# A change to a kernel

A Trainium2 kernel in Tile for eight cores. Each change is traced through the code before it is run; then its result is given, and at the end why.

## The inputs

From the reference program:

~~~python
kernel_name = 'mk_decoder_postln_d1_seqx_r8_0d24fe'
~~~

The reference program's inputs, by name, type and shape, before any split over the cores:

~~~text
x: bfloat16 [16, 100, 128]
ctx_1024: bfloat16 [16, 1444, 128]
L0_attn_Wh: bfloat16 [128, 128]
L0_attn_bh: bfloat16 [128]
L0_attn_Wq: bfloat16 [128, 128]
L0_attn_bq: bfloat16 [128]
L0_attn_Wk: bfloat16 [128, 128]
L0_attn_bk: bfloat16 [128]
L0_attn_Wv: bfloat16 [128, 128]
L0_attn_bv: bfloat16 [128]
L0_attn_beta: bfloat16 [128]
L0_attn_ln_w: bfloat16 [128]
L0_attn_ln_b: bfloat16 [128]
L0_attn_Wo: bfloat16 [128, 128]
L0_attn_bo: bfloat16 [128]
L0_xattn_qln_g: bfloat16 [128]
L0_xattn_qln_b: bfloat16 [128]
L0_xattn_kvln_g: bfloat16 [128]
L0_xattn_kvln_b: bfloat16 [128]
L0_xattn_Wq: bfloat16 [128, 128]
L0_xattn_Wk: bfloat16 [128, 128]
L0_xattn_Wv: bfloat16 [128, 128]
L0_xattn_Wg: bfloat16 [128, 128]
L0_xattn_bg: bfloat16 [128]
L0_xattn_Wo: bfloat16 [128, 128]
L0_ffn_Wr: bfloat16 [128, 8]
L0_ffn_Wg: bfloat16 [8, 128, 512]
L0_ffn_Wu: bfloat16 [8, 128, 512]
L0_ffn_Wd: bfloat16 [8, 512, 128]
~~~

## The kernel

This version passes the check below. Lines that stand in the diff are not repeated here, as marked.

~~~python
import math
import numpy as np
import ml_dtypes
import concourse.tile as tile
from concourse import bass, mybir
N_CORES = 8
NB = 2
NQ = 100
C = 128
NH = 16
KEYS = 1444
NT = 11
REM = KEYS - NT * 128
NE = 8
HID = 512
EPS = 1e-5
DEPTH_SCALE = 1.0 / math.sqrt(12)
F32 = mybir.dt.float32
BF16 = mybir.dt.bfloat16
ALU = mybir.AluOpType
# ... lines 21 to 29 stand in the diff
    j = np.arange(128)
# ... lines 31 to 42 stand in the diff
    return {"x": (ax, None, None), "ctx_1024": (ax, None, None)}
def kernel(tc, ins, outs):
    nc = tc.nc
    x, ctx, out = ins["x"], ins["ctx_1024"], outs[0]
    V, S, G, T = nc.vector, nc.scalar, nc.gpsimd, nc.tensor
    consts_d = nc.inline_tensor(_consts())
    from contextlib import ExitStack
# ... lines 50 to 56 stand in the diff
        def col(name):
            return ins[name][:].unsqueeze(1)
        xs = cp.tile([NQ, NB, C], BF16, name="xs")
        nc.sync.dma_start(out=xs[:], in_=x[:, :, :].rearrange("b n c -> n b c"))
        cst = cp.tile([128, C_END], BF16, name="cst")
# ... lines 62 to 110 stand in the diff
        wu = cp.tile([128, NE, HID], BF16, name="wu")
# ... lines 112 to 175 stand in the diff
            V.tensor_mul(at[:].rearrange("p (m h) -> p m h", h=NH),
                         p3[0:NQ, 0:128].rearrange("p (m h) -> p m h", h=NH),
# ... lines 178 to 380 stand in the diff
            cc.remote_dma_broadcast_einops(every[:], mine[:].rearrange("p b c -> p (b c)"), remote_sem=recv,
                                           repeat="R p f -> S p R f")
            cc.wait_inc(recv, 16, acquire=[every[:]])
        nc.sync.dma_start(out=out[:, :, :].rearrange("(r b) n c -> n r b c", b=NB),
                          in_=every[:].rearrange("p r (b c) -> p r b c", b=NB))
~~~

## The check

Each version is built for the chip and then run in the instruction-level simulator with its race detector on. The run must end, and the outputs must be finite and agree with the reference within bounds. A version can fail by a data race, a semaphore race, a deadlock, NaN or inf, wrong values, a read of memory that it has not written, or a refusal by the build. The simulator fills memory that was never written with NaN and refuses most reads of bytes that still belong to an earlier tile. Tile gives a tile its slot at its first write; tiles of one tag take their slots in the order in which the code first writes them, while other ready work may be reordered; a deadlock over slots is found when the kernel is built.

## Change 1, to the kernel above

~~~diff
--- before.py
+++ after.py
@@ -21,9 +21,8 @@
 ACT = mybir.ActivationFunctionType
 C_ID = 0
 C_M144 = 128
-C_SEL = C_M144 + 144
-C_QM = C_SEL + 144
-C_END = C_QM + 4
+C_HM = C_M144 + 144
+C_END = C_HM + 4
 def _consts():
     a = np.zeros((128, C_END), np.float32)
     a[:, C_ID:C_ID + 128] = np.eye(128)
@@ -31,12 +30,7 @@
     a[:, C_M144:C_M144 + 128] = (j[:, None] % NH) == (j[None, :] % NH)
     a[:, C_M144 + 128:C_M144 + 144] = (j[:, None] % NH) == np.arange(NH)[None, :]
     for i in range(4):
-        off = 9 * i if i < 3 else 0
-        for g in range(4):
-            for e in range(9):
-                a[32 * g + off + e, C_SEL + 36 * i + 9 * g + e] = 1.0
-    for i in range(4):
-        a[:, C_QM + i] = ((j % 32) // 8) == i
+        a[:, C_HM + i] = ((j % 32) // 8) == i
     return a.astype(ml_dtypes.bfloat16)
 def input_shard_spec():
     ax = ("core_a", "core_b", "hbm")
@@ -50,7 +44,7 @@
     with ExitStack() as es:
         cp = es.enter_context(tc.sbuf_pool(name="cp", bufs=1))
         wk = es.enter_context(tc.sbuf_pool(name="wk", bufs=2))
-        pp = es.enter_context(tc.sbuf_pool(name="pp", bufs=3))
+        pp = es.enter_context(tc.sbuf_pool(name="pp", bufs=4))
         ps = es.enter_context(tc.psum_pool(name="ps", bufs=2))
         def row(name):
             return ins[name][:].unsqueeze(0)
@@ -62,49 +56,46 @@
         S.dma_start(out=cst[:], in_=consts_d[:])
         ident = cst[:, C_ID:C_ID + 128]
         m144 = cst[:, C_M144:C_M144 + 144]
-        qmask = cst[:, C_QM:C_QM + 4]
+        hmask = cst[:, C_HM:C_HM + 4]
+        brow = cp.tile([1, 7, 128], BF16, name="brow")
+        BK, BQ, BV, BH, BETA, BO, BG = range(7)
+        for i, nm in enumerate(["attn_bk", "attn_bq", "attn_bv", "attn_bh", "attn_beta"]):
+            G.dma_start(out=brow[:, i, :], in_=row("L0_" + nm))
         wkvh = cp.tile([128, 3, 128], BF16, name="wkvh")
-        nc.sync.dma_start(out=wkvh[:, 0, :], in_=ins["L0_attn_Wk"][:, :])
-        S.dma_start(out=wkvh[:, 1, :], in_=ins["L0_attn_Wv"][:, :])
         wq = cp.tile([128, 128], BF16, name="wq")
-        nc.sync.dma_start(out=wq[:], in_=ins["L0_attn_Wq"][:, :])
-        S.dma_start(out=wkvh[:, 2, :], in_=ins["L0_attn_Wh"][:, :])
-        brow = cp.tile([2, 3, 128], BF16, name="brow")
-        G.memset(brow[:], 0.0)
-        bo_row = cp.tile([1, 128], BF16, name="bo_row")
-        bg_row = cp.tile([1, 128], BF16, name="bg_row")
-        bq_col = cp.tile([128, 1], BF16, name="bq_col")
-        G.dma_start(out=brow[0:1, 0, :], in_=row("L0_attn_bk"))
-        G.dma_start(out=brow[0:1, 1, :], in_=row("L0_attn_bv"))
-        G.dma_start(out=brow[0:1, 2, :], in_=row("L0_attn_bh"))
-        G.dma_start(out=brow[1:2, 2, :], in_=row("L0_attn_beta"))
-        G.dma_start(out=bq_col[:], in_=col("L0_attn_bq"))
+        xw = cp.tile([128, 5, 128], BF16, name="xw")
+        XQ, XK, XV, XG, XO = range(5)
         cx = cp.tile([128, 23, C], BF16, name="cx")
-        G.memset(cx[:, 11, :], 0.0)
-        groups = [(0, 4), (4, 4), (8, 3), (11, 1), (12, 4), (16, 4), (20, 3)]
+        wo = cp.tile([128, 128], BF16, name="wo")
+        lnw_b = cp.tile([NQ, 128], BF16, name="lnw_b")
+        lnb_b = cp.tile([NQ, 128], BF16, name="lnb_b")
+        lncol = cp.tile([128, 4], BF16, name="lncol")
         def load_ctx(b, t0, n, eng):
             s0 = 12 * b + t0
             eng.dma_start(out=cx[:, s0:s0 + n, :],
                           in_=ctx[b, 128 * t0:128 * (t0 + n), :].rearrange("(p t) d -> p t d", t=n))
+        V.memset(cx[:, 11, :], 0.0)
+        nc.sync.dma_start(out=wkvh[:, 0, :], in_=ins["L0_attn_Wk"][:, :])
+        nc.sync.dma_start(out=wq[:], in_=ins["L0_attn_Wq"][:, :])
+        nc.sync.dma_start(out=wkvh[:, 1, :], in_=ins["L0_attn_Wv"][:, :])
         load_ctx(0, 0, 4, nc.sync)
-        lnw_b = cp.tile([NQ, 128], BF16, name="lnw_b")
-        lnb_b = cp.tile([NQ, 128], BF16, name="lnb_b")
-        S.dma_start(out=lnw_b[:], in_=ins["L0_attn_ln_w"][:].partition_broadcast(NQ))
-        S.dma_start(out=lnb_b[:], in_=ins["L0_attn_ln_b"][:].partition_broadcast(NQ))
-        wo = cp.tile([128, 128], BF16, name="wo")
-        nc.sync.dma_start(out=wo[:], in_=ins["L0_attn_Wo"][:, :])
-        G.dma_start(out=bo_row[:], in_=row("L0_attn_bo"))
-        wraw = cp.tile([128, 5, 128], BF16, name="wraw")
-        for i, nm in enumerate(["Wq", "Wk", "Wv", "Wg", "Wo"]):
-            nc.sync.dma_start(out=wraw[:, i, :], in_=ins["L0_xattn_" + nm][:, :])
-        lncol = cp.tile([128, 4], BF16, name="lncol")
+        nc.sync.dma_start(out=wkvh[:, 2, :], in_=ins["L0_attn_Wh"][:, :])
+        nc.sync.dma_start(out=lnw_b[:], in_=ins["L0_attn_ln_w"][:].partition_broadcast(NQ))
+        nc.sync.dma_start(out=lnb_b[:], in_=ins["L0_attn_ln_b"][:].partition_broadcast(NQ))
+        nc.sync.dma_start(out=xw[:, XK, :], in_=ins["L0_xattn_Wk"][:, :])
+        nc.sync.dma_start(out=xw[:, XQ, :], in_=ins["L0_xattn_Wq"][:, :])
+        nc.sync.dma_start(out=xw[:, XV, :], in_=ins["L0_xattn_Wv"][:, :])
         for i, nm in enumerate(["kvln_g", "kvln_b", "qln_g", "qln_b"]):
             G.dma_start(out=lncol[:, i:i + 1], in_=col("L0_xattn_" + nm))
+        G.dma_start(out=brow[:, BO, :], in_=row("L0_attn_bo"))
+        G.dma_start(out=brow[:, BG, :], in_=row("L0_xattn_bg"))
+        nc.sync.dma_start(out=wo[:], in_=ins["L0_attn_Wo"][:, :])
         load_ctx(0, 4, 7, nc.sync)
+        nc.sync.dma_start(out=xw[:, XG, :], in_=ins["L0_xattn_Wg"][:, :])
+        nc.sync.dma_start(out=xw[:, XO, :], in_=ins["L0_xattn_Wo"][:, :])
         nc.sync.dma_start(out=cx[0:REM, 11, :], in_=ctx[0, 128 * NT:KEYS, :])
         nc.sync.dma_start(out=cx[64:64 + REM, 11, :], in_=ctx[1, 128 * NT:KEYS, :])
         load_ctx(1, 0, 11, nc.sync)
-        G.dma_start(out=bg_row[:], in_=row("L0_xattn_bg"))
         wr = cp.tile([128, NE], BF16, name="wr")
         nc.sync.dma_start(out=wr[:], in_=ins["L0_ffn_Wr"][:, :])
         wg = cp.tile([128, NE, HID], BF16, name="wg")
@@ -112,64 +103,67 @@
         wd = cp.tile([128, NE, HID], BF16, name="wd")
         for h in range(2):
             e = slice(4 * h, 4 * h + 4)
-            nc.sync.dma_start(out=wg[:, e, :], in_=ins["L0_ffn_Wg"][e, :, :].rearrange("e c h -> c e h"))
-            nc.sync.dma_start(out=wu[:, e, :], in_=ins["L0_ffn_Wu"][e, :, :].rearrange("e c h -> c e h"))
-            nc.sync.dma_start(out=wd[:, e, :], in_=ins["L0_ffn_Wd"][e, :, :].rearrange("e (p t) c -> p e (t c)", t=4))
-        ones2 = cp.tile([2, 128], BF16, name="ones2")
-        G.memset(ones2[:], 1.0)
-        neghalf = cp.tile([128, 8], F32, name="neghalf")
-        G.memset(neghalf[:], -0.5)
-        vext = cp.tile([128, 23, 4, 64], BF16, name="vext")
-        G.memset(vext[:], 0.0)
-        G.memset(vext[:, :, :, 0:36].rearrange("p t j (i e) -> p t j i e", e=9)[:, :, :, :, 8], 1.0)
-        kT = cp.tile([128, 23, 128], BF16, name="kT")
-        def psm():
-            return ps.tile([128, 512], F32, name="mm", tag="mm")
+            nc.sync.dma_start(out=wg[:, e, :], in_=ins["L0_ffn_Wg"][e].rearrange("e c h -> c e h"))
+            nc.sync.dma_start(out=wu[:, e, :], in_=ins["L0_ffn_Wu"][e].rearrange("e c h -> c e h"))
+            nc.sync.dma_start(out=wd[:, e, :].rearrange("p e (t c) -> p e t c", t=4),
+                              in_=ins["L0_ffn_Wd"][e].rearrange("e (p t) c -> p e t c", t=4))
+        ones = cp.tile([1, 2 * NQ], BF16, name="ones")
+        V.memset(ones[:], 1.0)
+        vo = cp.tile([NQ, NB, 144], BF16, name="vo")
+        V.memset(vo[:, :, 128:144], 1.0)
+        tw = cp.tile([1, 2], F32, name="tw")
+        S.activation(tw[:, 0:1], ones[:, 0:1], ACT.Sigmoid)
+        vext = cp.tile([128, 23, NH, 9], BF16, name="vext")
+        G.memset(vext[:, :, :, 8], 1.0)
+        xhT = cp.tile([128, 23, 128], BF16, name="xhT")
+        def psm(nm="mm", shape=(128, 512), dt=F32):
+            return ps.tile(list(shape), dt, name=nm, tag="mm", bufs=3)
         def pss():
             return ps.tile([128, 2, 512], F32, name="ss", tag="ss")
-        wT = cp.tile([128, 5, 128], BF16, name="wT")
-        def weight_T():
-            pt = ps.tile([128, 5, 128], BF16, name="wTp", tag="mm")
-            for i in range(5):
-                T.transpose(pt[:, i, :], wraw[:, i, :], ident)
-            S.copy(out=wT[:], in_=pt[:])
         def bn(src, nm):
             st = wk.tile([NQ, 6], F32, name="st" + nm)
             mv = wk.tile([NQ, 2], F32, name="mv" + nm)
             V.bn_stats(st[:], src)
             V.bn_aggr(mv[:], st[:])
             return mv
-        def rsqrt(dst, src, n):
-            G.tensor_tensor(out=dst, in0=src, in1=neghalf[0:src.shape[0], 0:n], op=ALU.pow)
+        def rsqrt(dst, var, eps):
+            G.tensor_scalar(dst, var, eps, -0.5, op0=ALU.add, op1=ALU.pow)
+        ptx = psm("xTp", (128, NB, NQ), BF16)
+        for b in range(NB):
+            T.transpose(ptx[:, b, :], xs[:, b, :], ident[0:NQ, 0:NQ])
+        xT = cp.tile([128, NB, NQ], BF16, name="xT")
+        V.tensor_copy(xT[:], ptx[:])
+        pkv = pss()
+        pq = psm("pq")
+        for b in range(NB):
+            T.matmul(pkv[0:NQ, b, 0:128], lhsT=ones[:, 0:NQ], rhs=brow[:, BK, :], start=True, stop=False)
+            T.matmul(pkv[0:NQ, b, 0:128], lhsT=xT[:, b, :], rhs=wkvh[:, 0, :], start=False, stop=True)
+        T.matmul(pq[:, 0:200], lhsT=brow[:, BQ, :], rhs=ones[:], start=True, stop=False)
+        T.matmul(pq[:, 0:200], lhsT=wq[:], rhs=xT[:].rearrange("c b q -> c (b q)"), start=False, stop=True)
+        ks = cp.tile([NQ, NB, 128], BF16, name="ks")
+        S.activation(ks[:], pkv[0:NQ, :, 0:128], ACT.Sigmoid)
+        qT = cp.tile([128, NB, NQ], BF16, name="qT")
+        S.activation(qT[:].rearrange("c b q -> c (b q)"), pq[:, 0:200], ACT.Sigmoid)
+        S.activation(tw[:, 1:2], ks[0:1, 0, 0:1], ACT.Exp)
+        pvh = pss()
+        for b in range(NB):
+            T.matmul(pvh[0:NQ, b, 0:128], lhsT=ones[:, 0:NQ], rhs=brow[:, BV, :], start=True, stop=False)
+            T.matmul(pvh[0:NQ, b, 0:128], lhsT=xT[:, b, :], rhs=wkvh[:, 1, :], start=False, stop=True)
+        V.tensor_copy(vo[:, :, 0:128], pvh[0:NQ, :, 0:128])
+        for b in range(NB):
+            T.matmul(pvh[0:NQ, b, 128:256], lhsT=ones[:, 0:NQ], rhs=brow[:, BH, :], start=True, stop=False)
+            T.matmul(pvh[0:NQ, b, 128:256], lhsT=ones[:, 0:NQ], rhs=brow[:, BETA, :], start=False, stop=False)
+            T.matmul(pvh[0:NQ, b, 128:256], lhsT=xT[:, b, :], rhs=wkvh[:, 2, :], start=False, stop=True)
+        hw = cp.tile([NQ, NB, 128], F32, name="hw")
+        hb = cp.tile([NQ, NB, 128], F32, name="hb")
         def phase_a(b):
             xb = xs[:, b, :]
-            pt = ps.tile([128, NQ], BF16, name="xTp", tag="mm")
-            T.transpose(pt[:], xb, ident[0:NQ, 0:NQ])
-            xT = wk.tile([128, NQ], BF16, name="xT")
-            V.tensor_copy(xT[:], pt[:])
-            pa = pss()
-            kvh = pa[0:NQ, 0, 0:384]
-            T.matmul(kvh, lhsT=xT[:], rhs=wkvh[:].rearrange("c a j -> c (a j)"), start=True, stop=False)
-            T.matmul(kvh, lhsT=ones2[:, 0:NQ], rhs=brow[:].rearrange("c a j -> c (a j)"), start=False, stop=True)
-            qp = pa[:, 1, 0:NQ]
-            T.matmul(qp, lhsT=wq[:], rhs=xT[:], start=True, stop=True)
-            ks = wk.tile([NQ, 128], BF16, name="ks")
-            S.activation(ks[:], pa[0:NQ, 0, 0:128], ACT.Sigmoid)
-            qT = wk.tile([128, NQ], BF16, name="qTa")
-            S.activation(qT[:], qp, ACT.Sigmoid, bias=bq_col[:])
-            vo = wk.tile([NQ, 144], BF16, name="vo")
-            G.memset(vo[:, 128:144], 1.0)
-            V.tensor_copy(vo[:, 0:128], pa[0:NQ, 0, 128:256])
-            hw = wk.tile([NQ, 128], F32, name="hw")
-            V.tensor_mul(hw[:], pa[0:NQ, 0, 256:384], lnw_b[:])
-            hb = wk.tile([NQ, 128], F32, name="hb")
-            V.tensor_mul(hb[:], pa[0:NQ, 0, 256:384], lnb_b[:])
             p2 = psm()
-            T.matmul(p2[:, 0:144], lhsT=ks[:], rhs=vo[:], start=True, stop=True)
+            T.matmul(p2[:, 0:144], lhsT=ks[:, b, :], rhs=vo[:, b, :], start=True, stop=True)
             M = wk.tile([128, 144], BF16, name="M")
             V.tensor_mul(M[:], p2[:, 0:144], m144)
             p3 = psm()
-            T.matmul(p3[0:NQ, 0:144], lhsT=qT[:], rhs=M[:], start=True, stop=True)
+            T.matmul(p3[0:NQ, 0:144], lhsT=qT[:, b, :], rhs=M[:], start=True, stop=True)
             r = wk.tile([NQ, 16], F32, name="rden")
             V.reciprocal(r[:], p3[0:NQ, 128:144])
             at = wk.tile([NQ, 128], F32, name="at")
@@ -178,203 +172,271 @@
                          r[:].unsqueeze(1).to_broadcast([NQ, 8, NH]))
             mv = bn(at[:], "a")
             rs = wk.tile([NQ, 1], F32, name="rsa")
-            ve = wk.tile([NQ, 1], F32, name="vea")
-            V.tensor_scalar_add(ve[:], mv[:, 1:2], EPS)
-            rsqrt(rs[:], ve[:], 1)
-            V.scalar_tensor_tensor(at[:], in0=at[:], scalar=mv[:, 0:1], in1=hw[:], op0=ALU.subtract, op1=ALU.mult)
+            rsqrt(rs[:], mv[:, 1:2], EPS)
+            V.scalar_tensor_tensor(at[:], in0=at[:], scalar=mv[:, 0:1], in1=hw[:, b, :],
+                                   op0=ALU.subtract, op1=ALU.mult)
             gt = wk.tile([NQ, 128], BF16, name="gt")
-            V.scalar_tensor_tensor(gt[:], in0=at[:], scalar=rs[:], in1=hb[:], op0=ALU.mult, op1=ALU.add)
-            pg = ps.tile([128, NQ], BF16, name="gTp", tag="mm")
+            V.scalar_tensor_tensor(gt[:], in0=at[:], scalar=rs[:], in1=hb[:, b, :], op0=ALU.mult, op1=ALU.add)
+            pg = psm("gTp", (128, NQ), BF16)
             T.transpose(pg[:], gt[:], ident[0:NQ, 0:NQ])
             gT = wk.tile([128, NQ], BF16, name="gT")
             V.tensor_copy(gT[:], pg[:])
             p4 = psm()
-            T.matmul(p4[0:NQ, 0:128], lhsT=gT[:], rhs=wo[:], start=True, stop=False)
-            T.matmul(p4[0:NQ, 0:128], lhsT=ones2[0:1, 0:NQ], rhs=bo_row[:], start=False, stop=True)
+            T.matmul(p4[0:NQ, 0:128], lhsT=ones[:, 0:NQ], rhs=brow[:, BO, :], start=True, stop=False)
+            T.matmul(p4[0:NQ, 0:128], lhsT=gT[:], rhs=wo[:], start=False, stop=True)
             y = wk.tile([NQ, 128], F32, name="ya")
             V.scalar_tensor_tensor(y[:], in0=p4[0:NQ, 0:128], scalar=0.0, in1=xb, op0=ALU.max, op1=ALU.add)
             mv = bn(y[:], "b")
-            v2 = wk.tile([NQ, 2], F32, name="v2")
-            V.tensor_scalar(v2[:, 0:1], mv[:, 1:2], 1.0 + EPS, EPS * EPS, op0=ALU.mult, op1=ALU.add)
-            V.tensor_scalar_add(v2[:, 1:2], mv[:, 1:2], EPS)
             r2 = wk.tile([NQ, 2], F32, name="r2")
-            rsqrt(r2[:], v2[:], 2)
+            rsqrt(r2[:, 0:1], mv[:, 1:2], EPS * EPS / (1.0 + EPS))
+            rsqrt(r2[:, 1:2], mv[:, 1:2], EPS)
             z = wk.tile([NQ, 128], BF16, name="z")
             V.tensor_scalar(z[:], y[:], mv[:, 0:1], r2[:, 0:1], op0=ALU.subtract, op1=ALU.mult)
-            x1 = wk.tile([NQ, 128], F32, name="x1")
-            pz = ps.tile([128, NQ], BF16, name="zTp", tag="mm")
+            pz = psm("zTp", (128, NQ), BF16)
             T.transpose(pz[:], z[:], ident[0:NQ, 0:NQ])
             qn = wk.tile([128, NQ], BF16, name="qn")
-            V.tensor_scalar(qn[:], pz[:], lncol[:, 2:3], lncol[:, 3:4], op0=ALU.mult, op1=ALU.add)
-            p5 = psm()
-            T.matmul(p5[:, 0:NQ], lhsT=wT[:, 0, :], rhs=qn[:], start=True, stop=True)
-            qbd = wk.tile([128, 4, NQ], BF16, name="qbd")
-            V.tensor_mul(qbd[:], p5[:, 0:NQ].unsqueeze(1).to_broadcast([128, 4, NQ]),
-                         qmask.unsqueeze(2).to_broadcast([128, 4, NQ]))
+            V.tensor_scalar(qn[:], pz[:], qg[:], lncol[:, 3:4], op0=ALU.mult, op1=ALU.add)
+            return y, mv, r2, qn
+        def make_u(b, qn):
+            U = cp.tile([128, NH * NQ], BF16, name="U%d" % b)
+            for g in range(4):
+                if b == 0:
+                    if g % 2 == 0:
+                        u2 = pss()
+                    up = u2[:, g % 2, :]
+                else:
+                    up = psm()[:]
+                for i in range(4):
+                    T.matmul(up[:, NQ * i:NQ * i + NQ], lhsT=A[:, g, 128 * i:128 * i + 128], rhs=qn[:],
+                             start=True, stop=True)
+                dst = U[:, 400 * g:400 * g + 400]
+                if b == 0 and g % 2 == 0:
+                    S.copy(out=dst, in_=up[:, 0:400])
+                else:
+                    V.tensor_copy(dst, up[:, 0:400])
+            return U
+        def phase_b(b, y, mv, r2, qn):
+            x1 = cp.tile([NQ, 128], F32, name="x1_%d" % b)
             V.tensor_scalar(x1[:], y[:], mv[:, 0:1], r2[:, 1:2], op0=ALU.subtract, op1=ALU.mult)
             p6 = psm()
-            T.matmul(p6[0:NQ, 0:128], lhsT=qn[:], rhs=wT[:, 3, :], start=True, stop=False)
-            T.matmul(p6[0:NQ, 0:128], lhsT=ones2[0:1, 0:NQ], rhs=bg_row[:], start=False, stop=True)
-            gate = wk.tile([NQ, 128], F32, name="gate")
+            T.matmul(p6[0:NQ, 0:128], lhsT=ones[:, 0:NQ], rhs=brow[:, BG, :], start=True, stop=False)
+            T.matmul(p6[0:NQ, 0:128], lhsT=qn[:], rhs=wT[:, 1, :], start=False, stop=True)
+            gate = cp.tile([NQ, 128], F32, name="gate%d" % b)
             S.activation(gate[:], p6[0:NQ, 0:128], ACT.Tanh, scale=0.5)
             G.tensor_scalar(gate[:], gate[:], 1.0, 0.5, op0=ALU.add, op1=ALU.mult)
-            return x1, qbd, gate
+            return x1, gate
+        groups = [(0, 4), (4, 4), (8, 4), (12, 4), (16, 4), (20, 3)]
         def prep(gi):
             t0, n = groups[gi]
             st = wk.tile([128, 4, 6], F32, name="cst6")
             mv = wk.tile([128, 4, 2], F32, name="cmv")
+            rs = wk.tile([128, 4], F32, name="crs")
             for t in range(n):
                 V.bn_stats(st[:, t, :], cx[:, t0 + t, :])
                 V.bn_aggr(mv[:, t, :], st[:, t, :])
-            ve = wk.tile([128, 4], F32, name="cve")
-            V.tensor_scalar_add(ve[:, 0:n], mv[:, 0:n, 1], EPS)
-            rs = wk.tile([128, 4], F32, name="crs")
-            rsqrt(rs[:, 0:n], ve[:, 0:n], n)
+            rsqrt(rs[:, 0:n], mv[:, 0:n, 1], EPS)
             xh = wk.tile([128, 4, 128], BF16, name="xh")
             for t in range(n):
                 V.tensor_scalar(xh[:, t, :], cx[:, t0 + t, :], mv[:, t, 0:1], rs[:, t:t + 1],
                                 op0=ALU.subtract, op1=ALU.mult)
-            pt = ps.tile([128, 4, 128], BF16, name="xhTp", tag="mm")
+            pt = psm("xhTp", (128, 4, 128), BF16)
             for t in range(n):
                 T.transpose(pt[:, t, :], xh[:, t, :], ident)
-            xhT = wk.tile([128, 4, 128], BF16, name="xhT")
-            V.tensor_scalar(xhT[:, 0:n, :], pt[:, 0:n, :], lncol[:, 0:1], lncol[:, 1:2], op0=ALU.mult, op1=ALU.add)
-            pk = psm()
-            T.matmul(pk[:, 0:128 * n], lhsT=wT[:, 1, :], rhs=xhT[:, 0:n, :].rearrange("p t k -> p (t k)"),
-                     start=True, stop=True)
-            V.tensor_copy(kT[:, t0:t0 + n, :].rearrange("p t k -> p (t k)"), pk[:, 0:128 * n])
+            V.tensor_scalar(xhT[:, t0:t0 + n, :], pt[:, 0:n, :], lncol[:, 0:1], lncol[:, 1:2],
+                            op0=ALU.mult, op1=ALU.add)
+        def vproj(gi):
+            t0, n = groups[gi]
             pv = psm()
             for t in range(n):
-                T.matmul(pv[:, 128 * t:128 * t + 128], lhsT=xhT[:, t, :], rhs=wT[:, 2, :], start=True, stop=True)
-            for t in range(n):
-                V.tensor_copy(
-                    vext[:, t0 + t, :, 0:36].rearrange("p j (i e) -> p i j e", e=9)[:, :, :, 0:8],
-                    pv[:, 128 * t:128 * t + 128].rearrange("p (i j e) -> p i j e", i=4, j=4))
+                T.matmul(pv[:, 128 * t:128 * t + 128], lhsT=xhT[:, t0 + t, :], rhs=wT[:, 0, :], start=True, stop=True)
+            V.tensor_copy(vext[:, t0:t0 + n, :, 0:8],
+                          pv[:, 0:128 * n].rearrange("p (t h e) -> p t h e", h=NH, e=8))
         SC = 1.0 / math.sqrt(8.0)
-        def att_tile(slot, parts, acc):
-            P = pp.tile([128, NH, NQ], BF16, name="P")
+        HALF = 8 * NQ
+        def score(slot, half, parts):
+            P = pp.tile([128, HALF + 28], BF16, name="P")
+            G.memset(P[:, HALF:HALF + 28], 0.0)
             rows = parts[-1][1] + parts[-1][2]
-            for half in range(2):
-                sp = pss()
-                for g2 in range(2):
-                    g = 2 * half + g2
-                    for (b, k0, kn, kv, first, last) in parts:
-                        T.matmul(sp[k0:k0 + kn, g2, 0:400], lhsT=kT[32 * g:32 * g + 32, slot, k0:k0 + kn],
-                                 rhs=qbds[b][32 * g:32 * g + 32, :, :].rearrange("p i q -> p (i q)"),
-                                 start=True, stop=True, tile_position=(32 * g, k0))
-                S.activation(P[0:rows, 8 * half:8 * half + 8, :].rearrange("p (g i) q -> p g (i q)", g=2),
-                             sp[0:rows, :, 0:400], ACT.Exp, scale=SC)
+            sp = pss()
+            for g2 in range(2):
+                c0 = HALF * half + 400 * g2
+                for (b, k0, kn, kv, first, last) in parts:
+                    T.matmul(sp[k0:k0 + kn, g2, 0:400], lhsT=xhT[:, slot, k0:k0 + kn],
+                             rhs=Us[b][:, c0:c0 + 400], start=True, stop=True, tile_position=(0, k0))
+            S.activation(P[0:rows, 0:HALF].rearrange("p (g c) -> p g c", g=2), sp[0:rows, :, 0:400],
+                         ACT.Exp, scale=SC)
+            return P
+        def apply(slot, half, parts, P):
             for (b, k0, kn, kv, first, last) in parts:
-                for j in range(4):
-                    T.matmul(acc[b][32 * j:32 * j + 32, 0:300],
-                             lhsT=vext[k0:k0 + kv, slot, j, 0:32], rhs=P[k0:k0 + kv, j:j + 9:4, :],
-                             start=first, stop=last, tile_position=(k0, 32 * j), skip_group_check=True)
-                for j in range(4):
-                    T.matmul(acc[b][32 * j:32 * j + 32, 300:400],
-                             lhsT=vext[k0:k0 + kv, slot, j, 27:59], rhs=P[k0:k0 + kv, 12 + j, :],
-                             start=False, stop=last, tile_position=(k0, 32 * j), skip_group_check=True)
-        def post_attn(b, acc, x1, gate):
-            ob = wk.tile([128, 400], BF16, name="ob")
-            V.tensor_copy(ob[:], acc[:, 0:400])
-            pt = psm()
-            for i in range(4):
-                T.matmul(pt[0:NQ, 36 * i:36 * i + 36], lhsT=ob[:, 100 * i:100 * i + 100],
-                         rhs=cst[:, C_SEL + 36 * i:C_SEL + 36 * i + 36], start=True, stop=True)
-            t9 = pt[0:NQ, 0:144].rearrange("q (h e) -> q h e", e=9)
+                for h in range(8):
+                    hh = 8 * half + h
+                    T.matmul(acc[:, b, 9 * hh:9 * hh + 9], lhsT=P[k0:k0 + kv, NQ * h:NQ * h + 128],
+                             rhs=vext[k0:k0 + kv, slot, hh, :], start=(first and hh == 0 and b == 0), stop=last,
+                             tile_position=(k0, 0), skip_group_check=True)
+        def layernorm(y, dst):
+            mv = bn(y, "c")
+            rs = wk.tile([NQ, 1], F32, name="rsc")
+            rsqrt(rs[:], mv[:, 1:2], EPS)
+            V.tensor_scalar(dst, y, mv[:, 0:1], rs[:], op0=ALU.subtract, op1=ALU.mult)
+        def post_attn(b, x1, gate):
+            t9 = acc[0:NQ, b, :].rearrange("q (h e) -> q h e", e=9)
             r = wk.tile([NQ, NH], F32, name="rx")
             V.reciprocal(r[:], t9[:, :, 8])
             yg = wk.tile([NQ, NH, 8], F32, name="yg")
             V.tensor_mul(yg[:], t9[:, :, 0:8], r[:].unsqueeze(2).to_broadcast([NQ, NH, 8]))
             yb = wk.tile([NQ, 128], BF16, name="yb")
             V.tensor_mul(yb[:], yg[:].rearrange("q h e -> q (h e)"), gate[:])
-            py = ps.tile([128, NQ], BF16, name="yTp", tag="mm")
+            py = psm("yTp", (128, NQ), BF16)
             T.transpose(py[:], yb[:], ident[0:NQ, 0:NQ])
             yT = wk.tile([128, NQ], BF16, name="yT")
             V.tensor_copy(yT[:], py[:])
             po = psm()
-            T.matmul(po[0:NQ, 0:128], lhsT=yT[:], rhs=wT[:, 4, :], start=True, stop=True)
+            T.matmul(po[0:NQ, 0:128], lhsT=yT[:], rhs=wT[:, 2, :], start=True, stop=True)
             y = wk.tile([NQ, 128], F32, name="yx")
             V.tensor_add(y[:], po[0:NQ, 0:128], x1[:])
-            return layernorm(y, "x2")
-        def layernorm(y, nm, dst=None):
-            mv = bn(y[:], "c")
-            ve = wk.tile([NQ, 1], F32, name="vec")
-            V.tensor_scalar_add(ve[:], mv[:, 1:2], EPS)
-            rs = wk.tile([NQ, 1], F32, name="rsc")
-            rsqrt(rs[:], ve[:], 1)
-            if dst is None:
-                o = wk.tile([NQ, 128], F32, name="ln" + nm)
-                dst = o[:]
-            else:
-                o = None
-            V.tensor_scalar(dst, y[:], mv[:, 0:1], rs[:], op0=ALU.subtract, op1=ALU.mult)
-            return o
-        def ffn(b, x2, dst):
+            x2 = cp.tile([NQ, 128], F32, name="x2_%d" % b)
+            layernorm(y[:], x2[:])
+            return x2
+        def route(b, x2):
             xb = wk.tile([NQ, 128], BF16, name="x2b")
             V.tensor_copy(xb[:], x2[:])
-            px = ps.tile([128, NQ], BF16, name="x2Tp", tag="mm")
+            px = psm("x2Tp", (128, NQ), BF16)
             T.transpose(px[:], xb[:], ident[0:NQ, 0:NQ])
-            xT = wk.tile([128, NQ], BF16, name="x2T")
-            V.tensor_copy(xT[:], px[:])
+            xT2 = cp.tile([128, NQ], BF16, name="x2T%d" % b)
+            V.tensor_copy(xT2[:], px[:])
             pr = psm()
-            T.matmul(pr[0:NQ, 0:NE], lhsT=xT[:], rhs=wr[:], start=True, stop=True)
+            T.matmul(pr[0:NQ, 0:NE], lhsT=xT2[:], rhs=wr[:], start=True, stop=True)
             lg = wk.tile([NQ, NE], F32, name="lg")
             V.tensor_copy(lg[:], pr[0:NQ, 0:NE])
             mx = wk.tile([NQ, 8], F32, name="mx")
             V.max(mx[:], lg[:])
             nm = wk.tile([NQ, 1], F32, name="nmx")
-            V.tensor_scalar_mul(nm[:], mx[:, 0:1], -1.0)
-            ex = wk.tile([NQ, NE], F32, name="ex")
-            S.activation(ex[:], lg[:], ACT.Exp, bias=nm[:])
-            sm = wk.tile([NQ, 1], F32, name="smx")
-            cw = wk.tile([NQ, NE], F32, name="cw")
-            V.scalar_tensor_tensor(cw[:], in0=lg[:], scalar=mx[:, 1:2], in1=ex[:], op0=ALU.is_ge, op1=ALU.mult,
-                                   accum_out=sm[:])
-            rr = wk.tile([NQ, 1], F32, name="rr")
-            V.reciprocal(rr[:], sm[:])
-            V.tensor_scalar(cw[:], cw[:], rr[:], DEPTH_SCALE, op0=ALU.mult, op1=ALU.mult)
-            cur = x2
+            V.tensor_scalar(nm[:], mx[:, 0:1], mx[:, 1:2], -0.5, op0=ALU.add, op1=ALU.mult)
+            th = wk.tile([NQ, NE], F32, name="th")
+            S.activation(th[:], lg[:], ACT.Tanh, bias=nm[:])
+            mk = wk.tile([NQ, NE], F32, name="mk")
+            V.tensor_scalar(mk[:], lg[:], mx[:, 1:2], 0.5 * DEPTH_SCALE, op0=ALU.is_ge, op1=ALU.mult)
+            cw = wk.tile([NQ, NE], BF16, name="cw")
+            V.scalar_tensor_tensor(cw[:], in0=th[:], scalar=1.0, in1=mk[:], op0=ALU.add, op1=ALU.mult)
+            dg = wk.tile([NQ, NE, NQ], BF16, name="dg")
+            V.tensor_mul(dg[:], ident[0:NQ, 0:NQ].unsqueeze(1).to_broadcast([NQ, NE, NQ]),
+                         cw[:].unsqueeze(2).to_broadcast([NQ, NE, NQ]))
+            xc = cp.tile([128, NE, NQ], BF16, name="xc%d" % b)
+            for k in range(2):
+                pc = psm()
+                T.matmul(pc[:, 0:400], lhsT=xb[:], rhs=dg[:, 4 * k:4 * k + 4, :].rearrange("q e n -> q (e n)"),
+                         start=True, stop=True)
+                if b == 1 and k == 0:
+                    S.copy(out=xc[:, 4 * k:4 * k + 4, :].rearrange("c e n -> c (e n)"), in_=pc[:, 0:400])
+                else:
+                    V.tensor_copy(xc[:, 4 * k:4 * k + 4, :].rearrange("c e n -> c (e n)"), pc[:, 0:400])
+            return xT2, xc
+        def ffn(b, xT2, xc):
+            po = acc2[b]
             for e in range(NE):
                 pgu = pss()
                 for t in range(4):
-                    T.matmul(pgu[:, 0, NQ * t:NQ * t + NQ], lhsT=wg[:, e, t::4], rhs=xT[:], start=True, stop=True)
+                    T.matmul(pgu[:, 0, NQ * t:NQ * t + NQ], lhsT=wg[:, e, t::4], rhs=xT2[:], start=True, stop=True)
                 for t in range(4):
-                    T.matmul(pgu[:, 1, NQ * t:NQ * t + NQ], lhsT=wu[:, e, t::4], rhs=xT[:], start=True, stop=True)
-                th = wk.tile([128, 400], F32, name="th")
-                S.activation(th[:], pgu[:, 0, 0:400], ACT.Silu)
+                    T.matmul(pgu[:, 1, NQ * t:NQ * t + NQ], lhsT=wu[:, e, t::4], rhs=xc[:, e, :], start=True, stop=True)
+                sg = wk.tile([128, 400], BF16, name="sg")
+                S.activation(sg[:], pgu[:, 0, 0:400], ACT.Silu)
                 hh = wk.tile([128, 400], BF16, name="hh")
-                V.tensor_mul(hh[:], th[:], pgu[:, 1, 0:400])
-                pe = psm()
+                V.tensor_mul(hh[:], sg[:], pgu[:, 1, 0:400])
                 for t in range(4):
-                    T.matmul(pe[0:NQ, 0:128], lhsT=hh[:, NQ * t:NQ * t + NQ], rhs=wd[:, e, 128 * t:128 * t + 128],
-                             start=(t == 0), stop=(t == 3))
-                nx = wk.tile([NQ, 128], F32, name="facc")
-                V.scalar_tensor_tensor(nx[:], in0=pe[0:NQ, 0:128], scalar=cw[:, e:e + 1], in1=cur[:],
-                                       op0=ALU.mult, op1=ALU.add)
-                cur = nx
-            layernorm(cur, "x3", dst=dst)
-        weight_T()
-        st = [phase_a(0)]
+                    T.matmul(po[0:NQ, 0:128], lhsT=hh[:, NQ * t:NQ * t + NQ], rhs=wd[:, e, 128 * t:128 * t + 128],
+                             start=(e == 0 and t == 0), stop=(e == NE - 1 and t == 3))
+            return po
+        wkm = cp.tile([128, 4, 128], BF16, name="wkm")
+        A = cp.tile([128, 4, 512], BF16, name="A")
+        wT = cp.tile([128, 3, 128], BF16, name="wT")
+        qg = cp.tile([128, 1], F32, name="qg")
+        def weights():
+            G.tensor_mul(wkm[:], xw[:, XK, :].unsqueeze(1).to_broadcast([128, 4, 128]),
+                         hmask.unsqueeze(2).to_broadcast([128, 4, 128]))
+            for gp in range(2):
+                pa = pss()
+                for g2 in range(2):
+                    g = 2 * gp + g2
+                    T.matmul(pa[:, g2, :], lhsT=xw[32 * g:32 * g + 32, XQ, :],
+                             rhs=wkm[32 * g:32 * g + 32, :, :].rearrange("p i d -> p (i d)"),
+                             start=True, stop=True, tile_position=(32 * g, 0))
+                S.copy(out=A[:, 2 * gp:2 * gp + 2, :], in_=pa[:])
+            V.tensor_scalar_mul(qg[:], lncol[:, 2:3], (1.0 + EPS) ** -0.5)
+            pt = psm("wTp", (128, 3, 128), BF16)
+            for k, i in enumerate((XV, XG, XO)):
+                T.transpose(pt[:, k, :], xw[:, i, :], ident)
+            S.copy(out=wT[:], in_=pt[:])
+        for b in range(NB):
+            V.tensor_mul(hw[:, b, :], pvh[0:NQ, b, 128:256], lnw_b[:])
+            V.tensor_mul(hb[:, b, :], pvh[0:NQ, b, 128:256], lnb_b[:])
+        weights_done = False
+        a0 = phase_a(0)
+        weights()
+        Us = [make_u(0, a0[3]), None]
         prep(0)
-        st.append(phase_a(1))
-        qbds = [s[1] for s in st]
-        accs = [ps.tile([128, 512], F32, name="acc%d" % b, tag="acc") for b in range(2)]
+        acc = ps.tile([128, 2, 144], F32, name="acc", tag="acc", bufs=1)
+        steps = []
         for t in range(NT):
-            if t in (0, 4):
-                prep({0: 1, 4: 2}[t])
-            if t == 8:
+            for half in range(2):
+                steps.append((t, half, [(0, 0, 128, 128, t == 0, False)]))
+        for half in range(2):
+            steps.append((11, half, [(0, 0, 64, REM, False, True), (1, 64, 64, REM, True, False)]))
+        for t in range(NT):
+            for half in range(2):
+                steps.append((12 + t, half, [(1, 0, 128, 128, False, t == NT - 1)]))
+        st = [None, None]
+        state = {}
+        def fill(k):
+            if k == 1:
+                vproj(0)
+                st[0] = phase_b(0, *a0)
+            elif k == 2:
+                prep(1)
+            elif k == 4:
+                vproj(1)
+                state["a1"] = phase_a(1)
+            elif k == 8:
+                Us[1] = make_u(1, state["a1"][3])
+            elif k == 10:
+                prep(2)
+            elif k == 12:
+                st[1] = phase_b(1, *state["a1"])
+                vproj(2)
+            elif k == 16:
                 prep(3)
+            elif k == 18:
+                vproj(3)
+            elif k == 24:
                 prep(4)
-            att_tile(t, [(0, 0, 128, 128, t == 0, False)], accs)
-        att_tile(11, [(0, 0, 64, REM, False, True), (1, 64, 64, REM, True, False)], accs)
-        for t in range(NT):
-            if t in (0, 4):
-                prep({0: 5, 4: 6}[t])
-            att_tile(12 + t, [(1, 0, 128, 128, False, t == NT - 1)], accs)
+            elif k == 26:
+                vproj(4)
+            elif k == 28:
+                state["x2"] = post_attn(0, *st[0])
+            elif k == 32:
+                prep(5)
+            elif k == 34:
+                vproj(5)
+            elif k == 36:
+                state["r0"] = route(0, state["x2"])
+        pend = []
+        for k, (slot, half, parts) in enumerate(steps):
+            P = score(slot, half, parts)
+            pend.append((slot, half, parts, P))
+            if len(pend) > 2:
+                apply(*pend.pop(0))
+            fill(k)
+        for p in pend:
+            apply(*p)
         mine = cp.tile([NQ, NB, C], BF16, name="mine")
-        x2s = [post_attn(b, accs[b], st[b][0], st[b][2]) for b in range(2)]
-        for b in range(2):
-            ffn(b, x2s[b], mine[:, b, :])
+        x2s = [state["x2"], post_attn(1, *st[1])]
+        acc2 = [psm("facc0"), psm("facc1")]
+        r1 = route(1, x2s[1])
+        for b, rr in ((0, state["r0"]), (1, r1)):
+            po = ffn(b, *rr)
+            y = wk.tile([NQ, 128], F32, name="yf")
+            V.tensor_add(y[:], po[0:NQ, 0:128], x2s[b][:])
+            layernorm(y[:], mine[:, b, :])
         every = cp.tile([NQ, N_CORES, NB * C], BF16, name="every")
         with tc.collective(replica_groups=[list(range(8))], shared_outs=[every[:]], sems=1) as cc:
             (recv,) = cc.sems
~~~

### Trace

1. The diff, in order.
   - Constants: `C_SEL` goes, and `C_HM` gives `hmask` (4 columns).
   - Pool `pp` goes from 3 to 4 bufs.
   - Loads: one `brow` [1,7,128], `xw` [128,5,128], reordered DMAs, and a V memset of `cx[:, 11, :]`.
   - Set-up: `ones`, `vo`, `vext` [128,23,16,9], `xhT`; `psm` takes 3 slots of tag `mm`.
   - Projections for both batches move ahead into `pkv`, `pq`, `pvh`.
   - `phase_a` reads a new tile `qg`; `make_u`, `phase_b`, `prep` and `vproj` are split out.
   - `score`/`apply` replace `att_tile`; one `acc` [128,2,144] replaces two tiles.
   - `post_attn`, `route` and `ffn` are reshaped; `weights()` is new; the driver becomes a step list with `fill(k)`.

2. PSUM space. `mm` takes 3 banks. `ss` takes 2 slots of 2 × 2048 B, which is 4 banks. `acc` takes 2 × 144 × 4 = 1152 B, one bank. The sum is 8 of 8, so it fits.

3. Projections. `brow` indices 0 to 4 are loaded in order bk, bq, bv, bh, beta, and BO and BG by later DMAs; each is written before its matmul in the code. `pkv` holds batch b in bank b, and each `start=True` closes before another group opens there. In `pvh`, columns 0:128 are finished when the second group starts in the same bank. That start clears bits and not data, as the Trainium skill's PSUM page states, so `vo` still gets its values.

4. Do the `P` windows read unwritten bytes? `lhsT=P[k0:k0 + kv, NQ * h:NQ * h + 128]` at h=7 covers 700 to 827. The Exp writes 0:800 and the memset writes 800:828. For slot 11, `rows` = 64 + 64 = 128. Every byte has a writer.

5. The step schedule. Steps 0 to 21 are slots 0 to 10, steps 22 and 23 are slot 11, and steps 24 to 45 are slots 12 to 22. Slot 4 is scored at k=8, after `prep(1)` at k=2. Slot 8 is scored at k=16, after `prep(2)` at k=10. Slot 20 is scored at k=40, after `prep(5)` at k=32. The first `apply` comes at k=2, after `vproj(0)` at k=1. `Us[1]` is needed at k=22 and made at k=8. Batch 0 ends with the applies at k=24 and 25, before `post_attn(0)` at k=28. The schedule closes.

6. Accumulation flags in `acc`. `start=(first and hh == 0 and b == 0)` fires once, at slot 0, half 0, head 0. It clears the whole bank in all four quadrants. Later heads and batch 1 find clear bits, overwrite first and then add. The values close.

7. Can two row tiles meet in `acc`? Slot 11 has parts `(0, 0, 64, REM, ...)` and `(1, 64, 64, REM, ...)`, with REM = 36. The eight matmuls of part 0 use `tile_position` (0,0) and those of part 1 use (64,0). Both write all 128 partitions of the one bank holding `acc[:, 0]` and `acc[:, 1]`. Before the change, `acc[b]` were two tiles. The PSUM page says different row tiles may not access one bank at the same time, and K=36 on rows 0 and 64 are disjoint row groups. No wait stands between head 7 of part 0 and head 0 of part 1. A bank conflict at k=24 is therefore possible, provided execution gets that far.

8. `weights()`. `pa[:, g2, :]` is a full bank per g, so row tiles 32g land in separate banks. `wkm`, `A` and `wT` are written from loaded `xw`. A[c,i,d] sums Wq[j,c]·Wk[j,d] over head 4g+i, which matches U columns 400g+100i.

9. Who writes `qg` before its first read? The allocation is `qg = cp.tile([128, 1], F32, name="qg")`. The only writer is `V.tensor_scalar_mul(qg[:], lncol[:, 2:3], (1.0 + EPS) ** -0.5)` inside `weights()`. The reader is in `phase_a`: `V.tensor_scalar(qn[:], pz[:], qg[:], lncol[:, 3:4], op0=ALU.mult, op1=ALU.add)`.

10. The order of the calls is `a0 = phase_a(0)`, then `weights()`, then `Us = [make_u(0, a0[3]), None]`. So for b=0 the read of `qg` is issued before its write. Could the scheduler put the write first? Dependencies follow the order in which the code issues accesses, so the later write is a write after a read and must stay behind it. No earlier line writes `qg`: the set-up writes `lncol`, `tw`, `ones`, `vo` and `vext`, and `xw` is another tile. The old code read `lncol[:, 2:3]` directly, which a DMA filled. `phase_a(1)` at k=4 comes after the write and is sound; the call for b=0 is not.

11. Does `phase_a(0)` read any other late tile? `hw` and `hb` are written by the loop just before it, and `wT` is used only in `phase_b` and later. Only `qg` is out of order.

12. Router arithmetic: `nm` = -0.5(m0+m1), and 0.5(1+tanh((m0-m1)/2)) is the two-way softmax. `acc2` takes its slots at first write, in `ffn`, so `route(1)` is not starved of `mm` slots.

13. Ranking. The read of `qg` in batch 0 is certain on every schedule and comes before any attention step. `qg`, with no write yet, has no slot, or holds bytes never written. The row-tile conflict in `acc` lies later. The forecast is a failure on reading unwritten memory, met at the first `qn`.

Verdict before the run: it reads memory that it has not written, or goes out of bounds (chance of passing: 3 in 100).

### Result

The version was refused by the build.

~~~text
AssertionError: tensor_scalar on nc.gpsimd: op0=add and op1=pow must each be one of bypass, add, subtract, mult, max, min, is_equal, is_gt, is_ge, is_le, is_lt, the Pool engine's TENSOR_SCALAR op set (neuron-cc: NCC_IXCG966 "Instruction engine check failed (Pool)"; a bit-vector op pair is a Vector-engine-only form there, NCC_IBIR766). not_equal and the bit-vector ops run on nc.vector.tensor_scalar; divide, pow, mod and abs_max on neither engine's tensor_scalar
~~~

## Trying a fix

The message refuses `G.tensor_scalar(dst, var, eps, -0.5, op0=ALU.add, op1=ALU.pow)`: `pow` is outside the Pool op set, and neither engine's `tensor_scalar` takes it. The new `rsqrt` set this off. The old form ran an add on `V` and then a Pool `tensor_tensor` with `neghalf`; a repair needs that pair, and one helper serves every caller. Three faults behind it need mending too. `phase_a(0)` reads `qg` before `weights()` writes it, as step 10 found. The same read pairs F32 `qg[:]` with BF16 `lncol[:, 3:4]`, although the Trainium skill's VectorE page asks for one dtype. Step 7's two row tiles in the `acc` bank get separate banks here: each batch gets one and `mm` drops to 2.

~~~diff
--- before.py
+++ after.py
@@ -110,4 +110,6 @@
         ones = cp.tile([1, 2 * NQ], BF16, name="ones")
         V.memset(ones[:], 1.0)
+        neghalf = cp.tile([128, 4], F32, name="neghalf")
+        G.memset(neghalf[:], -0.5)
         vo = cp.tile([NQ, NB, 144], BF16, name="vo")
         V.memset(vo[:, :, 128:144], 1.0)
@@ -118,5 +120,5 @@
         xhT = cp.tile([128, 23, 128], BF16, name="xhT")
         def psm(nm="mm", shape=(128, 512), dt=F32):
-            return ps.tile(list(shape), dt, name=nm, tag="mm", bufs=3)
+            return ps.tile(list(shape), dt, name=nm, tag="mm", bufs=2)
         def pss():
             return ps.tile([128, 2, 512], F32, name="ss", tag="ss")
@@ -128,5 +130,6 @@
             return mv
         def rsqrt(dst, var, eps):
-            G.tensor_scalar(dst, var, eps, -0.5, op0=ALU.add, op1=ALU.pow)
+            V.tensor_scalar_add(dst, var, eps)
+            G.tensor_tensor(out=dst, in0=dst, in1=neghalf[0:dst.shape[0], 0:dst.shape[1]], op=ALU.pow)
         ptx = psm("xTp", (128, NB, NQ), BF16)
         for b in range(NB):
@@ -196,5 +199,5 @@
             T.transpose(pz[:], z[:], ident[0:NQ, 0:NQ])
             qn = wk.tile([128, NQ], BF16, name="qn")
-            V.tensor_scalar(qn[:], pz[:], qg[:], lncol[:, 3:4], op0=ALU.mult, op1=ALU.add)
+            V.tensor_scalar(qn[:], pz[:], qg[:, 0:1], qg[:, 1:2], op0=ALU.mult, op1=ALU.add)
             return y, mv, r2, qn
         def make_u(b, qn):
@@ -272,5 +275,5 @@
                     hh = 8 * half + h
                     T.matmul(acc[:, b, 9 * hh:9 * hh + 9], lhsT=P[k0:k0 + kv, NQ * h:NQ * h + 128],
-                             rhs=vext[k0:k0 + kv, slot, hh, :], start=(first and hh == 0 and b == 0), stop=last,
+                             rhs=vext[k0:k0 + kv, slot, hh, :], start=(first and hh == 0), stop=last,
                              tile_position=(k0, 0), skip_group_check=True)
         def layernorm(y, dst):
@@ -280,5 +283,5 @@
             V.tensor_scalar(dst, y, mv[:, 0:1], rs[:], op0=ALU.subtract, op1=ALU.mult)
         def post_attn(b, x1, gate):
-            t9 = acc[0:NQ, b, :].rearrange("q (h e) -> q h e", e=9)
+            t9 = acc[0:NQ, b, 0:144].rearrange("q (h e) -> q h e", e=9)
             r = wk.tile([NQ, NH], F32, name="rx")
             V.reciprocal(r[:], t9[:, :, 8])
@@ -351,5 +354,7 @@
         A = cp.tile([128, 4, 512], BF16, name="A")
         wT = cp.tile([128, 3, 128], BF16, name="wT")
-        qg = cp.tile([128, 1], F32, name="qg")
+        qg = cp.tile([128, 2], F32, name="qg")
+        V.tensor_scalar_mul(qg[:, 0:1], lncol[:, 2:3], (1.0 + EPS) ** -0.5)
+        V.tensor_copy(qg[:, 1:2], lncol[:, 3:4])
         def weights():
             G.tensor_mul(wkm[:], xw[:, XK, :].unsqueeze(1).to_broadcast([128, 4, 128]),
@@ -363,5 +368,4 @@
                              start=True, stop=True, tile_position=(32 * g, 0))
                 S.copy(out=A[:, 2 * gp:2 * gp + 2, :], in_=pa[:])
-            V.tensor_scalar_mul(qg[:], lncol[:, 2:3], (1.0 + EPS) ** -0.5)
             pt = psm("wTp", (128, 3, 128), BF16)
             for k, i in enumerate((XV, XG, XO)):
@@ -376,5 +380,5 @@
         Us = [make_u(0, a0[3]), None]
         prep(0)
-        acc = ps.tile([128, 2, 144], F32, name="acc", tag="acc", bufs=1)
+        acc = ps.tile([128, 2, 512], F32, name="acc", tag="acc", bufs=1)
         steps = []
         for t in range(NT):
~~~

The add and the `tensor_tensor` power are forms that the earlier kernel already used, and `dst` is F32 everywhere. `qg` is now written before `phase_a(0)`, with both scalars F32. PSUM stays at 2 + 4 + 2 = 8 banks, and each `acc` bank has one start. Two `mm` slots suffice, since only `facc0` and `facc1` outlive a step and `route(1)` precedes them. The new row tile of 64 by 128 and the BF16 routing weights remain risks. Chance of passing: 77 in 100.

The patched version passed the check.

The run confirms that the build takes the split `rsqrt` and that the whole patched version passes; it was not run on a chip. The refusal is cured. The run tests none of the `qg` order, the scalar dtypes or the bank split alone. The patch gives up the third `mm` slot and the one-bank `acc`. The try's "The old form ran an add on `V`" misses `v2[:, 0:1]`, which took mult and add. Its "a repair needs that pair" is too strict: `add` is in the Pool list, so the add could stay in a Pool `tensor_scalar`, and only the power has to leave that form.

## Why change 1 failed

The deciding rule comes from the message: each op of a Pool `tensor_scalar` must be in that form's list. Before the change these lines were protected by using another form, a Pool `tensor_tensor` whose exponent was a tensor, so the list did not apply to its power. The message does not name the call; likely it is the first one traced, in `phase_a(0)`, before its read of `qg`.

On a chip. The build refuses this version, so no program exists and nothing reaches a chip.

The trace in hindsight. No step visited `rsqrt`. Step 1 left out the hunk that replaced `tensor_tensor` by `tensor_scalar` with `op1=ALU.pow`, so the legality of a new Pool op pair was never tested. The removed lines showed the sign: `pow` had stood only in `tensor_tensor`, with a -0.5 tensor built for it.

Steps 9 and 10 are right that `phase_a(0)` reads `qg` before `weights()` writes it; the patched version moves the write ahead. They did not notice that the same read also pairs an F32 scalar with a BF16 one. Step 13 ranked the `qg` read as the first failure, but the refusal comes earlier in the same call, so that read was never run.

Step 7's row-tile conflict was not run either; the patched version puts the two batches in separate banks. Step 11 overlooks that `vproj` also reads `wT`, and that `vproj(0)` comes before `phase_b(0)`; both come after `weights()`, so `wT` is sound.

To carry over. When a change gives a `tensor_scalar` on Pool or Vector an op it did not have, as here by fusing two instructions, check each of its ops against the op set that form accepts on that engine; `pow` accepted in `tensor_tensor` is not thereby accepted in `tensor_scalar`.
